# A change to a kernel

A Trainium2 kernel in Tile for eight cores. Each change is traced through the code before it is run; then its result is given, and at the end why.

## The inputs

From the reference program:

~~~python
kernel_name = 'mk_early_fusion_d1_tok_img2048_r4_1f2298'
~~~

The reference program's inputs, by name, type and shape, before any split over the cores:

~~~text
x: bfloat16 [8, 256, 64, 2]
txt: bfloat16 [8, 128, 512]
L0_tok_log_dt: bfloat16 [256]
L0_tok_log_w_real: bfloat16 [256, 64]
L0_tok_w_imag: bfloat16 [256, 64]
L0_attn_W_to_kv: bfloat16 [128, 512]
L0_attn_W_compress: bfloat16 [64, 128]
L0_attn_ln_gamma: bfloat16 [64]
L0_attn_ln_beta: bfloat16 [64]
L0_attn_W_q_comp: bfloat16 [64, 64]
L0_attn_W_kv_comp: bfloat16 [128, 64]
L0_attn_W_comp2lat: bfloat16 [128, 64]
L0_attn_W_out_res: bfloat16 [512, 128]
L0_attn_b_out_res: bfloat16 [512]
L0_ffn_gate_weight: bfloat16 [8, 512]
L0_ffn_gate_w: bfloat16 [8, 352, 512]
L0_ffn_up_w: bfloat16 [8, 352, 512]
L0_ffn_down_w: bfloat16 [8, 512, 352]
L0_ffn_sh_gate_w: bfloat16 [704, 512]
L0_ffn_sh_up_w: bfloat16 [704, 512]
L0_ffn_sh_down_w: bfloat16 [512, 704]
~~~

## The kernel

This version passes the check below. Parts that the changes do not touch are left out, as marked.

~~~python
import math
import ml_dtypes
import numpy as np
from concourse import mybir
BF = mybir.dt.bfloat16
F32 = mybir.dt.float32
AF = mybir.ActivationFunctionType
ALU = mybir.AluOpType
AX = mybir.AxisListType
GROUPS = [list(range(8))]
ALL = ("core_a", "core_b", "hbm")
T = 384
TOK = 256
HS = 32
D = 512
F = 352
FS = 704
NE = 8
MAGIC = 12582912.0
# ... lines 20 to 35 left out
def _consts():
    c = {}
    lv = np.concatenate([8 * np.arange(8), np.arange(8), 64 * np.arange(8), [1]]).astype(np.float32)
    kx = np.zeros((98, 2, 25, 32), np.float32)
# ... lines 40 to 48 left out
    kx[96, 0, 24] = 0.25
# ... lines 50 to 77 left out
CB = {}
# ... lines 79 to 83 left out
def kernel(tc, ins, outs):
    nc = tc.nc
    out = outs[0]
    pe, act, dve, pool, sp = nc.tensor, nc.scalar, nc.vector, nc.gpsimd, nc.sync
    C = {k: nc.inline_tensor(v, name="cst_" + k) for k, v in _consts().items()}
    LNEXP = "natural_log_exp_and_others"
    with tc.sbuf_pool(name="sb", bufs=1) as sb, tc.psum_pool(name="ps", bufs=8) as pp:
        sa_cm = tc.tile_pool(name="sa", bufs=1)
        sa = sa_cm.__enter__()
        def st(shape, dt, name):
            return sb.tile(shape, dt, name=name)
        def sx(shape, dt, name, tag=None):
            return sa.tile(shape, dt, name=name, tag=tag or name)
        def ps(name, dt=F32, cols=None):
            cols = cols or (512 if dt == F32 else 1024)
            return pp.tile([128, cols], dt, name=name, tag="ps")
        act.preload_act_table_set(LNEXP)
        ldt = sx([32, 1], BF, "ldt")
# ... lines 102 to 109 stand in the diff
        sp.dma_start(out=kx[:].rearrange("p j f -> p (j f)"), in_=C["kx"][:, :])
        identf = sx([32, 32], F32, "identf")
        sp.dma_start(out=identf[:], in_=C["identf"][:, :])
        ident = st([128, 128], BF, "ident")
        sp.dma_start(out=ident[:], in_=C["ident"][:, :])
        xs = sx([128, 2, 64, 2], BF, "xs")
        xf = ins["x"][:, :, :, :].rearrange("(t c) h n r -> t (c h) (n r)", t=2)
        for t in range(2):
            sp.dma_start(out=xs[:, t].rearrange("p n r -> p (n r)"), in_=xf[t])
# ... lines 119 to 126 left out
        for t, nm in ((wg_n, "L0_ffn_gate_w"), (wu_n, "L0_ffn_up_w")):
# ... lines 128 to 132 left out
        sp.dma_start(out=wkv[:], in_=ins["L0_attn_W_to_kv"][:, :])
        wcp = sx([64, 128], BF, "wcp")
        sp.dma_start(out=wcp[:], in_=ins["L0_attn_W_compress"][:, :])
        cbt = st([128, CBW], BF, "cbt")
        sp.dma_start(out=cbt[:], in_=C["cb"][:, :])
        K_ = {n: cbt[:, a:b] for n, (a, b) in CB.items()}
        txn = sx([128, 512], BF, "txn")
        sp.dma_start(out=txn[:], in_=ins["txt"][0, :, :])
        wq = sx([64, 64], BF, "wq")
        sp.dma_start(out=wq[:], in_=ins["L0_attn_W_q_comp"][:, :])
        wkvc = sx([128, 64], BF, "wkvc")
        sp.dma_start(out=wkvc[:], in_=ins["L0_attn_W_kv_comp"][:, :])
        gb = sx([128, 2, 64], BF, "gb")
        for j, nm in enumerate(("L0_attn_ln_gamma", "L0_attn_ln_beta")):
            sp.dma_start(out=gb[:, j], in_=ins[nm][:].unsqueeze(0).to_broadcast([128, 64]))
        wc2 = sx([128, 64], BF, "wc2")
        sp.dma_start(out=wc2[:], in_=ins["L0_attn_W_comp2lat"][:, :])
        wor = sx([128, 4, 128], BF, "wor")
        sp.dma_start(out=wor[:], in_=ins["L0_attn_W_out_res"][:, :].rearrange("(a p) f -> p a f", p=128))
        wo = st([65, 512], BF, "wo")
# ... lines 153 to 159 stand in the diff
            act.activation(out=wr[:], in_=lwr[:], func=AF.Exp)
            dtp = sx([32, 1], F32, "dtp")
            dve.tensor_scalar(out=dtp[:], in0=dt_[:], scalar1=1.0 / (2 * math.pi), scalar2=None, op0=ALU.mult)
            def dup(ap, n=32):
# ... lines 164 to 169 stand in the diff
            mid = sx([32, 64], BF, "mid")
            dve.tensor_scalar(out=ph[:], in0=wim[:], scalar1=dtp[:, 0:1], scalar2=None, op0=ALU.mult)
            dve.tensor_copy(out=hi[:], in_=ph[:])
            act.copy(out=dd(A[0:32, :]), in_=dup(hi[:]))
            dve.tensor_tensor(out=r1[:], in0=ph[:], in1=hi[:], op=ALU.subtract)
# ... lines 175 to 200 stand in the diff
            act.activation(out=mgf[:, 0:512], in_=sga[:, 0:512], func=AF.Exp, scale=-1.0)
# ... lines 202 to 207 stand in the diff
                    dve.scalar_tensor_tensor(out=t2[:, j, a:b], in0=Rr[:, j, a:b], scalar=MAGIC, in1=x[j][:, 0:b - a],
                                             op0=ALU.subtract, op1=ALU.subtract)
            w2 = sx([32, 2, 64], F32, "w2")
            nat = sx([32, 2, 64, 2], F32, "nat")
            dve.tensor_tensor(out=w2[:, 0], in0=wr[0:32], in1=wr[0:32], op=ALU.mult)
            dve.tensor_tensor(out=w2[:, 1], in0=wim[0:32], in1=wim[0:32], op=ALU.mult)
            dve.tensor_tensor(out=w2[:, 0], in0=w2[:, 0], in1=w2[:, 1], op=ALU.add)
            dve.reciprocal(out=w2[:, 1], in_=w2[:, 0])
            dve.scalar_tensor_tensor(out=nat[:, 0], in0=dup(wr[0:32]), scalar=-1.0, in1=dup(w2[:, 1]), op0=ALU.mult, op1=ALU.mult)
            dve.scalar_tensor_tensor(out=nat[:, 1], in0=dup(wim[0:32]), scalar=-1.0, in1=dup(w2[:, 1]), op0=ALU.mult, op1=ALU.mult)
            iwp = ps("iwp")
            for j in range(2):
                pe.transpose(iwp[:, 32 * j:32 * j + 32], nat[:, j].rearrange("p n r -> p (n r)"), identf[:])
            iw = sx([128, 2, HS], F32, "iw")
            dve.tensor_copy(out=iw[:].rearrange("p a b -> p (a b)"), in_=iwp[:, 0:64])
            xd = sx([128, 2, 2, 64, 2], BF, "xd")
            for t in range(2):
# ... lines 225 to 231 stand in the diff
            for j in range(2):
                act.activation(out=sf[:, j, 0:512], in_=t2[:, j, 0:512], func=AF.Sin, scale=SC)
            act.activation(out=so[:], in_=t2[:, :, 768:800], func=AF.Sin, scale=SC)
            last_sin = act.activation(out=sf[:, :, 512:768], in_=t2[:, :, 512:768], func=AF.Sin, scale=SC)
            act.preload_act_table_set(LNEXP)
            cps = ps("cps", BF)
            for t in range(2):
                for r in range(2):
                    pe.transpose(cps[:, 256 * r + 128 * t:256 * r + 128 * t + 128], xd[:, t, r].rearrange("p n d -> p (n d)"), ident[:])
            cb = sx([128, 2, 8, HS], BF, "cb")
            act.copy(out=cb[:].rearrange("p a b c -> p (a b c)"), in_=cps[:, 0:512])
            sgu_o = sx([128, 8, 88], BF, "sgu_o")
# ... lines 244 to 256 left out
            gt_o = sx([128, 4, F], BF, "gt_o")
            ut_o = sx([128, 4, F], BF, "ut_o")
            for (src, dst) in ((wg_n, gt_o), (wu_n, ut_o)):
                for kk in range(2):
                    wp = ps("wp", BF)
                    for k2 in range(2):
                        k = 2 * kk + k2
                        for a, n in ((0, 128), (1, 128), (2, 96)):
                            pe.transpose(wp[:, F * k2 + 128 * a:F * k2 + 128 * a + n],
                                         src[0:n, a, 128 * k:128 * k + 128], ident[0:n, 0:n])
                    act.copy(out=dst[:, 2 * kk:2 * kk + 2, :], in_=wp[:, 0:2 * F].rearrange("p (k f) -> p k f", k=2))
            SGU = st([128, 8, 768], BF, "SGU")
            pool.memset(SGU[:, :, FS:768], 0.0)
            SGUv = SGU[:, :, 0:FS].rearrange("p k (r f) -> p k r f", r=NE)
# ... lines 271 to 281 stand in the diff
            pool.memset(sq64[0:64, :], 1.0 / 64)
            pool.memset(sq64[64:128, :], -1.0 / 64)
            mneg = st([128, 128], BF, "mneg")
            pool.memset(mneg[64:128, :], -1.0 / 64)
            SE = math.sqrt(1e-5)
# ... lines 287 to 292 left out
            vv = st([128, 3, 128], BF, "vv")
            pool.memset(vv[:, :, 64:128], 1.0)
            oT = st([65, T], BF, "oT")
# ... lines 296 to 324 left out
            dve.tensor_tensor(out=tg[:, :, 16:24], in0=s_[:, :, 16:24], in1=mg[:, 16:24].unsqueeze(1).to_broadcast([128, 2, 8, HS]), op=ALU.mult)
            tm = sx([128, 2, 2, HS], F32, "tm")
            dve.tensor_tensor(out=tm[:], in0=one[:].unsqueeze(2).to_broadcast([128, 2, 2, HS]),
                              in1=iw[:].unsqueeze(1).to_broadcast([128, 2, 2, HS]), op=ALU.mult)
            qq = sx([128, 2, HS], BF, "qq")
            dve.tensor_tensor(out=qq[:, 0], in0=tm[:, 0, 0], in1=tm[:, 1, 1], op=ALU.subtract)
            dve.tensor_tensor(out=qq[:, 1], in0=tm[:, 0, 1], in1=tm[:, 1, 0], op=ALU.add)
            dve.tensor_tensor(out=e2a[:, PA:8], in0=e2a[:, PA:8], in1=e2b[:, PA:8], op=ALU.add)
# ... lines 333 to 339 stand in the diff
            uv = sx([128, 2, 8, HS], BF, "uv")
            dve.tensor_tensor(out=uv[:, 0], in0=tu[:, 0, 0], in1=tu[:, 1, 1], op=ALU.subtract)
            dve.tensor_tensor(out=uv[:, 1], in0=tu[:, 0, 1], in1=tu[:, 1, 0], op=ALU.add)
            wccp = ps("wccp")
            for k in range(4):
                pe.matmul(wccp[:, 64 * k:64 * k + 64], lhsT=wkvC[:, 128 * k:128 * k + 128], rhs=wcpT[:], start=True, stop=True)
            act.copy(out=wccA[:, :, 0:64], in_=wccp[:, 0:256].rearrange("p (a b) -> p a b", a=4))
            qkvp = ps("qkvp")
            pe.matmul(qkvp[0:65, 0:128], lhsT=wqg[:], rhs=K_["rq"][0:64], start=True, stop=True)
            pe.matmul(qkvp[0:65, 128:448], lhsT=wkg[:], rhs=K_["rk"], start=True, stop=True)
# ... lines 350 to 354 left out
            gwT = st([128, 4, 8], BF, "gwT")
            act.copy(out=gwT[:].rearrange("p a b -> p (a b)"), in_=gwp[:, 0:32])
            wsp = ps("wsp")
            for k in range(4):
                o = slice(128 * k, 128 * k + 128)
                pe.matmul(wsp[:, o], lhsT=ident[:], rhs=wkv[:, o], start=True, stop=False)
                pe.matmul(wsp[:, o], lhsT=wor[:, k, :], rhs=ident[:], start=False, stop=True)
            wsum = sx([128, 512], BF, "wsum")
            act.copy(out=wsum[:], in_=wsp[:])
            hx = st([128, 4, 128], BF, "hx")
            txp = ps("txp", BF)
# ... lines 366 to 372 stand in the diff
                sh = [128, n, 8, h1 - h0]
                e.tensor_tensor(out=dst[:, k0:k1, :, h0:h1], in0=cb[:, j, :, h0:h1].unsqueeze(1).to_broadcast(sh),
                                in1=uv[:, j, k0:k1, h0:h1].unsqueeze(2).to_broadcast(sh), op=ALU.mult)
            snd = sx([128, 8, 4, HS], BF, "snd")
            e2f = e2a[:].rearrange("p a b h -> p (a b) h")
            g1v = g1[:].rearrange("p (k s) c h -> p s k c h", s=2)
            def g_half(hh):
                h0, h1 = 16 * hh, 16 * hh + 16
                gprod(pool, g2, 1, 0, PA, h0, h1)
                gprod(dve, g1, 0, 0, 8, h0, h1)
                gprod(dve, g2, 1, PA, 8, h0, h1)
                dve.tensor_tensor(out=g1[:, PA:8, :, h0:h1], in0=g1[:, PA:8, :, h0:h1], in1=g2[:, PA:8, :, h0:h1], op=ALU.subtract)
                dve.tensor_tensor(out=g1[:, 0:PA, :, h0:h1], in0=g1[:, 0:PA, :, h0:h1], in1=g2[:, 0:PA, :, h0:h1], op=ALU.subtract)
            def kp_half(hh):
                h0 = 16 * hh
                kp = ps("kp%d" % hh)
                for h in range(16):
                    for s in range(2):
                        pe.matmul(kp[64 * s:64 * s + 64, 32 * h:32 * h + 32], lhsT=e2f[:, :, h0 + h],
                                  rhs=g1v[:, s, :, :, h0 + h], start=True, stop=True)
                src = kp[:].rearrange("p (h k c) -> p c k h", h=16, k=4)
                if hh == 0:
                    act.copy(out=snd[:, :, :, 0:16], in_=src)
                else:
                    dve.tensor_copy(out=snd[:, 0:4, :, 16:32], in_=src[:, 0:4])
                    act.copy(out=snd[:, 4:8, :, 16:32], in_=src[:, 4:8])
            qk = st([128, 3, T], BF, "qk")
            mt = st([128, T], BF, "mt")
            def hpart(k, lo, n):
                if lo >= TOK:
                    return hx[:, k, lo - TOK:lo - TOK + n]
                return rcv[:, lo // HS:(lo + n) // HS, k, :]
            def norm_qkv(lo):
                n = 128
                sl_ = slice(lo, lo + n)
# ... lines 408 to 412 left out
                if lo >= TOK:
                    act.activation(out=hsq[:], in_=hx[:].rearrange("p k t -> p (k t)"), func=AF.Square, scale=SE)
                    hv = [hsq[:, 128 * k:128 * k + 128] for k in range(4)]
                else:
# ... lines 417 to 420 left out
                    hv = [hq[:, :, k, :] for k in range(4)]
# ... lines 422 to 438 left out
                pe.matmul(qp[:, 384:448], lhsT=ch[:, sl_], rhs=wqkv[:, 384:448], start=True, stop=True)
                dve.tensor_tensor(out=qk[:, 0:3, sl_], in0=qp[:, 0:384].rearrange("p (j t) -> p j t", j=3),
                                  in1=K_["cs3"].rearrange("p (j t) -> p j t", j=3)[:, :, sl_], op=ALU.mult)
                yield
                act.copy(out=vv[:, i, 0:64], in_=qp[:, 384:448])
                act.copy(out=mt[64:128, sl_], in_=ccp[64:128, 0:n])
                yield
            tx = norm_qkv(TOK)
            n0 = norm_qkv(0)
# ... lines 448 to 453 stand in the diff
            wom = sx([65, 1], F32, "wom")
# ... lines 455 to 475 stand in the diff
                wp = ps("wp", BF)
                for j in range(14):
                    jb = 14 * q + j
                    n = 64 if jb == 27 else 128
                    s__ = dnf[:, 128 * jb:128 * jb + 128] if jb < 22 else sd_n[:, 128 * (jb - 22):128 * (jb - 22) + n]
                    pe.transpose(wp[0:n, 64 * j:64 * j + 64], s__, ident[0:64, 0:64])
                if q == 0:
                    act.copy(out=dt_o[:, 0:14, :].rearrange("p a b -> p (a b)"), in_=wp[:, 0:896])
                else:
                    act.copy(out=dt_o[:, 14:27, :].rearrange("p a b -> p (a b)"), in_=wp[:, 0:832])
# ... lines 486 to 491 stand in the diff
            mx = st([128, 3], BF, "mx")
            def softmax_mx(i, s__):
                n = 128 * (i + 1)
                qi = qk[:, 0, 128 * i:n]
                pe.matmul(s__, lhsT=qi, rhs=qk[:, 1, 0:n], start=True, stop=False)
                pe.matmul(s__, lhsT=qi, rhs=qk[:, 2, 0:n], start=False, stop=False)
                pe.matmul(s__[:, n - 128:n], lhsT=ident[:], rhs=K_["mask"], start=False, stop=True)
                dve.tensor_reduce(out=mx[:, i:i + 1], in_=s__, axis=AX.X, op=ALU.max)
            def scores_t(j, t0, dst, first):
                for r in (1, 2):
                    pe.matmul(dst, lhsT=qk[:, r, 128 * j:128 * j + 128], rhs=qk[:, 0, t0:T if t0 else 128], start=(r == 1 and first), stop=False)
                if 128 * j >= t0:
                    o = 128 * j - t0
                    pe.matmul(dst[:, o:o + 128] if t0 == 0 else dst[:, 0:128], lhsT=K_["mask"], rhs=ident[:], start=False, stop=False)
            def minus_mx(i, dst, last):
                pe.matmul(dst, lhsT=mx[:, i:i + 1].to_broadcast([128, 128]), rhs=K_["nident"], start=False, stop=last)
            lns = st([128, 128], F32, "lns")
            rin = st([64, T], F32, "rin")
# ... lines 510 to 528 left out
            for k in range(4):
                o_ = hc0[:, 128 * k:128 * k + 128]
                pe.matmul(o_, lhsT=ident[:], rhs=hpart(k, 0, 128), start=(k == 0), stop=False)
                pe.matmul(o_, lhsT=mneg[64:128, :], rhs=mt[64:128, 0:128], start=False, stop=False)
            act.activation(out=lns[64:128, 0:128], in_=ov0[64:128, 0:128], func=AF.Ln)
            act.activation(out=rin[:, 0:128], in_=lns[64:128, 0:128], func=AF.Exp, scale=-1.0)
            next(n1)
            dve.tensor_tensor(out=oT[0:64, 0:128], in0=ov0[0:64, 0:128], in1=rin[:, 0:128], op=ALU.mult)
            for k in range(4):
                pe.matmul(hc0[:, 128 * k:128 * k + 128], lhsT=woc[:, 128 * k:128 * k + 128], rhs=oT[:, 0:128], start=False, stop=(k == 3))
            h20 = st([128, 512], BF, "h20")
# ... lines 540 to 545 stand in the diff
            v20 = st([128, 128], F32, "v20")
# ... lines 547 to 720 stand in the diff
~~~

## The check

Each version is built for the chip and then run in the instruction-level simulator with its race detector on. The run must end, and the outputs must be finite and agree with the reference within bounds. A version can fail by a data race, a semaphore race, a deadlock, NaN or inf, wrong values, a read of memory that it has not written, or a refusal by the build. The simulator fills memory that was never written with NaN and refuses most reads of bytes that still belong to an earlier tile. Tile gives a tile its slot at its first write; tiles of one tag take their slots in the order in which the code first writes them, while other ready work may be reordered; a deadlock over slots is found when the kernel is built.

## Change 1, to the kernel above

~~~diff
--- before.py
+++ after.py
@@ -102,8 +102,8 @@
         lwr = sx([32, 64], BF, "lwr")
         wim = sx([32, 64], BF, "wim")
         act.dma_start(out=ldt[:], in_=ins["L0_tok_log_dt"][:].rearrange("(p f) -> p f", f=1))
-        sp.dma_start(out=wim[:], in_=ins["L0_tok_w_imag"][:, :])
-        act.dma_start(out=lwr[:], in_=ins["L0_tok_log_w_real"][:, :])
+        sp.dma_start(out=lwr[:], in_=ins["L0_tok_log_w_real"][:, :])
+        act.dma_start(out=wim[:], in_=ins["L0_tok_w_imag"][:, :])
         kx = sx([98, 2, 25 * HS], BF, "kx", "kd")
         A = sx([98, 128], BF, "A")
         sp.dma_start(out=A[96:98, :], in_=C["r2"][:, :])
@@ -153,7 +153,7 @@
         sp.dma_start(out=wo[64:65, :], in_=ins["L0_attn_b_out_res"][:].rearrange("(p f) -> p f", p=1))
         gw_n = sx([8, 512], BF, "gw_n")
         sp.dma_start(out=gw_n[:], in_=ins["L0_ffn_gate_weight"][:, :])
-        with tc.manual_schedule(engines={mybir.EngineType.PE, mybir.EngineType.Activation, mybir.EngineType.DVE}):
+        with tc.manual_schedule(engines={mybir.EngineType.PE, mybir.EngineType.Activation, mybir.EngineType.DVE, mybir.EngineType.Pool}):
             dt_ = sx([32, 1], F32, "dt_")
             wr = sx([32, 64], F32, "wr")
             act.activation(out=dt_[:], in_=ldt[:], func=AF.Exp)
@@ -164,6 +164,13 @@
                 return ap.unsqueeze(2).to_broadcast([n, 64, 2])
             def dd(ap):
                 return ap.rearrange("p (n r) -> p n r", r=2)
+            S_ = sx([64, 128], BF, "S_")
+            sg = sx([32, 64], F32, "sg")
+            sh_ = sx([32, 64], BF, "sh_")
+            dve.tensor_scalar(out=sg[:], in0=wr[:], scalar1=dt_[:, 0:1], scalar2=None, op0=ALU.mult)
+            dve.tensor_copy(out=sh_[:], in_=sg[:])
+            act.copy(out=dd(S_[0:32, :]), in_=dup(sh_[:]))
+            dve.tensor_tensor(out=dd(S_[32:64, :]), in0=dup(sg[:]), in1=dup(sh_[:]), op=ALU.subtract)
             ph = sx([32, 64], F32, "ph")
             hi = sx([32, 64], BF, "hi")
             r1 = sx([32, 64], F32, "r1")
@@ -175,26 +182,15 @@
             dve.tensor_copy(out=mid[:], in_=r1[:])
             act.copy(out=dd(A[32:64, :]), in_=dup(mid[:]))
             dve.tensor_tensor(out=dd(A[64:96, :]), in0=dup(r1[:]), in1=dup(mid[:]), op=ALU.subtract)
-            S_ = sx([64, 128], BF, "S_")
-            sg = sx([32, 64], F32, "sg")
-            sh_ = sx([32, 64], BF, "sh_")
-            dve.tensor_scalar(out=sg[:], in0=wr[:], scalar1=dt_[:, 0:1], scalar2=None, op0=ALU.mult)
-            dve.tensor_copy(out=sh_[:], in_=sg[:])
-            act.copy(out=dd(S_[0:32, :]), in_=dup(sh_[:]))
-            dve.tensor_tensor(out=dd(S_[32:64, :]), in0=dup(sg[:]), in1=dup(sh_[:]), op=ALU.subtract)
             sga, sgk = ps("sga"), ps("sgk")
+            pe.matmul(sga[:, 0:512], lhsT=S_[:], rhs=kx[0:64, 0, 0:512], start=True, stop=True)
+            pe.matmul(sgk[:, 0:288], lhsT=S_[:], rhs=kx[0:64, 0, 512:800], start=True, stop=True)
             xa = [ps("xa0"), ps("xa1")]
             xk = [ps("xk0"), ps("xk1")]
             for j in range(2):
                 pe.matmul(xa[j][:, 0:512], lhsT=A[:], rhs=kx[:, j, 0:512], start=True, stop=True)
             for j in range(2):
                 pe.matmul(xk[j][:, 0:288], lhsT=A[:], rhs=kx[:, j, 512:800], start=True, stop=True)
-            pe.matmul(sga[:, 0:512], lhsT=S_[:], rhs=kx[0:64, 0, 0:512], start=True, stop=True)
-            pe.matmul(sgk[:, 0:288], lhsT=S_[:], rhs=kx[0:64, 0, 512:800], start=True, stop=True)
-            Rr = sx([128, 2, 800], F32, "Rr")
-            t2 = sx([128, 2, 800], F32, "t2")
-            act.activation(out=Rr[:, 1, 0:512], in_=xa[1][:, 0:512], func=AF.Copy, bias=MAGIC)
-            act.activation(out=Rr[:, 1, 512:800], in_=xk[1][:, 0:288], func=AF.Copy, bias=MAGIC)
             mg = sx([128, 24, HS], BF, "mg")
             mgo = sx([128, HS], F32, "mgo")
             mgf = mg[:].rearrange("p l h -> p (l h)")
@@ -202,6 +198,10 @@
             act.activation(out=mgf[:, 512:768], in_=sgk[:, 0:256], func=AF.Exp, scale=-1.0)
             act.activation(out=mgo[:], in_=sgk[:, 256:288], func=AF.Exp, scale=-1.0)
             act.preload_act_table(AF.Sin)
+            Rr = sx([128, 2, 800], F32, "Rr", "rg")
+            t2 = sx([128, 2, 800], F32, "t2")
+            act.activation(out=Rr[:, 1, 0:512], in_=xa[1][:, 0:512], func=AF.Copy, bias=MAGIC)
+            act.activation(out=Rr[:, 1, 512:800], in_=xk[1][:, 0:288], func=AF.Copy, bias=MAGIC)
             for (x, a, b) in ((xa, 0, 512), (xk, 512, 800)):
                 dve.tensor_scalar(out=Rr[:, 0, a:b], in0=x[0][:, 0:b - a], scalar1=MAGIC, scalar2=None, op0=ALU.add)
                 for j in range(2):
@@ -225,7 +225,7 @@
                 for r in range(2):
                     pool.tensor_scalar(out=xd[:, t, r], in0=xs[:, t, :, r].unsqueeze(2).to_broadcast([128, 64, 2]),
                                        scalar1=2.0, scalar2=None, op0=ALU.mult)
-            s_ = sx([128, 2, 24, HS], BF, "s_")
+            s_ = sx([128, 2, 24, HS], BF, "s_", "stu")
             so = sx([128, 2, HS], F32, "so")
             sf = s_[:].rearrange("p j l h -> p j (l h)")
             SC = -2 * math.pi
@@ -271,11 +271,6 @@
             GT = st([128, 4, NE, F], BF, "GT")
             UT = st([128, 4, NE, F], BF, "UT")
             DT = st([128, 8, 28, 64], BF, "DT")
-            with tc.collective(replica_groups=GROUPS, shared_outs=[SGUv, GT[:]], sems=2, stream="w0") as cc:
-                for i, (o_, i_) in enumerate(((SGUv, sgu_o[:]), (GT[:], gt_o[:]))):
-                    inc = cc.remote_dma_broadcast_einops(o_, i_, remote_sem=cc.sems[i], repeat="R p k f -> S p k R f")
-                    cc.wait_inc(cc.sems[i], inc, acquire=[o_])
-            w0_trig = cc.last_trigger
             o512 = st([128, 128], BF, "o512")
             pool.memset(o512[:], 1.0 / 512)
             sq64 = st([128, 64], BF, "sq64")
@@ -333,7 +328,11 @@
             dve.tensor_tensor(out=e2a[:, 0:PA], in0=e2a[:, 0:PA], in1=e2b[:, 0:PA], op=ALU.add)
             wkvC = sx([128, 512], BF, "wkvC")
             dve.tensor_scalar(out=wkvC[:], in0=wkv[:], scalar1=kvm[:, 0:1], scalar2=None, op0=ALU.add)
-            tu = sx([128, 2, 2, 8, HS], BF, "tu")
+            with tc.collective(replica_groups=GROUPS, shared_outs=[SGUv, GT[:, 0:2]], sems=2, stream="w0") as cc:
+                for i, (o_, i_) in enumerate(((SGUv, sgu_o[:]), (GT[:, 0:2], gt_o[:, 0:2]))):
+                    inc = cc.remote_dma_broadcast_einops(o_, i_, remote_sem=cc.sems[i], repeat="R p k f -> S p k R f")
+                    cc.wait_inc(cc.sems[i], inc, acquire=[o_])
+            tu = sx([128, 2, 2, 8, HS], BF, "tu", "stu")
             for y in range(2):
                 dve.tensor_tensor(out=tu[:, y], in0=tg[:, :, 16:24],
                                   in1=qq[:, y].unsqueeze(1).unsqueeze(1).to_broadcast([128, 2, 8, HS]), op=ALU.mult)
@@ -366,7 +365,7 @@
             for k in range(4):
                 pe.transpose(txp[:, 128 * k:128 * k + 128], txn[:, 128 * k:128 * k + 128], ident[:])
             act.copy(out=hx[:].rearrange("p k t -> p (k t)"), in_=txp[:, 0:512])
-            g1 = sx([128, 8, 8, HS], BF, "g1")
+            g1 = sx([128, 8, 8, HS], BF, "g1", "rg")
             g2 = sx([128, 8, 8, HS], BF, "g2", "eg")
             def gprod(e, dst, j, k0, k1, h0, h1):
                 n = k1 - k0
@@ -448,6 +447,9 @@
             n1 = norm_qkv(128)
             g_half(0)
             kp_half(0)
+            g_half(1)
+            kp_half(1)
+            next(tx)
             wop = ps("wop")
             pe.matmul(wop[0:64, :], lhsT=wc2[:], rhs=wsum[:], start=True, stop=True)
             act.copy(out=wo[0:64, :], in_=wop[0:64, :])
@@ -455,21 +457,16 @@
             woj = sx([65, 512], BF, "woj", "jk")
             act.activation(out=woj[:], in_=wo[:], func=AF.Copy, scale=-1.0 / D, accum_out=wom[:])
             next(tx)
-            g_half(1)
+            next(tx)
             woc = st([65, 512], BF, "woc")
             dve.tensor_scalar(out=woc[:], in0=wo[:], scalar1=wom[:, 0:1], scalar2=None, op0=ALU.add)
-            kp_half(1)
-            next(tx)
-            next(tx)
             rcv = st([128, 8, 4, HS], BF, "rcv")
-            with tc.issue_after(w0_trig.ins):
-                with tc.collective(replica_groups=GROUPS, shared_outs=[rcv[:]], sems=1, stream="tok") as cc:
-                    inc = cc.remote_dma_broadcast_einops(
-                        rcv[:].rearrange("p r k h -> p r (k h)"), snd[:].rearrange("p c k h -> p c (k h)"),
-                        remote_sem=cc.sems[0], rearrange="R p S f -> S p R f")
-                    cc.wait_inc(cc.sems[0], inc, acquire=[rcv[:]])
-                    tok_trig = cc.last_trigger
-            dt_o = sx([128, 28, 64], BF, "dt_o", "kd")
+            with tc.collective(replica_groups=GROUPS, shared_outs=[rcv[:]], sems=1, stream="tok") as cc:
+                inc = cc.remote_dma_broadcast_einops(
+                    rcv[:].rearrange("p r k h -> p r (k h)"), snd[:].rearrange("p c k h -> p c (k h)"),
+                    remote_sem=cc.sems[0], rearrange="R p S f -> S p R f")
+                cc.wait_inc(cc.sems[0], inc, acquire=[rcv[:]])
+            dt_o = st([128, 28, 64], BF, "dt_o")
             pool.memset(dt_o[64:128, 27, :], 0.0)
             dnf = dn_n[:].rearrange("p e f -> p (e f)")
             for q in range(2):
@@ -486,6 +483,13 @@
                     act.copy(out=dt_o[0:64, 27, :], in_=wp[0:64, 832:896])
             for _ in tx:
                 pass
+            with tc.collective(replica_groups=GROUPS, shared_outs=[GT[:, 2:4], UT[:], DT[:, :, 14:28]], sems=3, stream="w1") as cc:
+                for i, (o_, i_, pat) in enumerate((
+                        (GT[:, 2:4], gt_o[:, 2:4], "R p k f -> S p k R f"),
+                        (UT[:], ut_o[:], "R p k f -> S p k R f"),
+                        (DT[:, :, 14:28].rearrange("p r j h -> p r (j h)"), dt_o[:, 14:28].rearrange("p j h -> p (j h)"), "R p f -> S p R f"))):
+                    inc = cc.remote_dma_broadcast_einops(o_, i_, remote_sem=cc.sems[i], repeat=pat)
+                    cc.wait_inc(cc.sems[i], inc, acquire=[o_])
             hs = st([128, 4, TOK], BF, "hs")
             for k in range(4):
                 pool.tensor_copy(out=hs[:, k].rearrange("p (r h) -> p r h", r=8), in_=rcv[:, :, k, :])
@@ -540,6 +544,8 @@
             hq0 = st([128, 512], BF, "hq0")
             act.activation(out=hq0[:], in_=hc0[:], func=AF.Square)
             dve.tensor_copy(out=h20[:], in_=hc0[:])
+            s12 = [ps("s1"), ps("s2")]
+            softmax_mx(1, s12[0][:, 0:256])
             vq0 = ps("vq0")
             for k in range(4):
                 pe.matmul(vq0[:, 0:128], lhsT=o512[:], rhs=hq0[:, 128 * k:128 * k + 128], start=(k == 0), stop=(k == 3))
@@ -547,174 +553,214 @@
             rs0 = st([128, 128], BF, "rs0")
             act.activation(out=v20[:], in_=vq0[:, 0:128], func=AF.Ln, bias=e10[:, 1:2])
             act.activation(out=rs0[:], in_=v20[:], func=AF.Exp, scale=-0.5)
+            softmax_mx(2, s12[1][:, 0:384])
             act.preload_act_table_set("exp_and_others")
             x20 = st([128, 4, 128], BF, "x20")
             dve.tensor_tensor(out=x20[:], in0=h20[:].rearrange("p (k t) -> p k t", k=4), in1=rs0[:].unsqueeze(1).to_broadcast([128, 4, 128]), op=ALU.mult)
-        with tc.issue_after(tok_trig.ins):
-            with tc.collective(replica_groups=GROUPS, shared_outs=[UT[:], DT[:]], sems=2, stream="w1") as cc:
-                for i, (o_, i_, pat) in enumerate((
-                        (UT[:], ut_o[:], "R p k f -> S p k R f"),
-                        (DT[:].rearrange("p r j h -> p r (j h)"), dt_o[:].rearrange("p j h -> p (j h)"), "R p f -> S p R f"))):
-                    inc = cc.remote_dma_broadcast_einops(o_, i_, remote_sem=cc.sems[i], repeat=pat)
-                    cc.wait_inc(cc.sems[i], inc, acquire=[o_])
-        sa_cm.__exit__(None, None, None)
-        lb_cm = tc.tile_pool(name="lb", bufs=1, reuse_waits="tile")
-        lb = lb_cm.__enter__()
-        fw_cm = tc.tile_pool(name="fw", bufs=3)
-        fw = fw_cm.__enter__()
-        wbb = lb.tile([128, NE, T], BF, name="wbb")
-        at = lb.tile([128, 28, T], BF, name="at")
-        def router(i0, m, x):
-            r = range(m)
-            lp = ps("lp")
-            for i in r:
-                for k in range(4):
-                    pe.matmul(lp[:, 8 * i:8 * i + 8], lhsT=x[:, k, 128 * i:128 * i + 128], rhs=gwT[:, k, :], start=(k == 0), stop=(k == 3))
-            nm = "%d" % i0
-            lg = st([128, m, 8], F32, "lg" + nm)
-            dve.tensor_copy(out=lg[:].rearrange("p a b -> p (a b)"), in_=lp[:, 0:8 * m])
-            m8 = st([128, m, 8], F32, "m8" + nm)
-            for i in r:
-                dve.max(out=m8[:, i], in_=lg[:, i])
-            le = st([128, m, 8], F32, "le" + nm)
-            sh = [128, m, 8]
-            dve.tensor_tensor(out=le[:], in0=lg[:], in1=m8[:, :, 0:1].to_broadcast(sh), op=ALU.subtract)
-            last = act.activation(out=le[:], in_=le[:], func=AF.Exp)
-            ls = st([128, m], F32, "ls" + nm)
-            dve.tensor_reduce(out=ls[:], in_=le[:], axis=AX.X, op=ALU.add)
-            dve.reciprocal(out=ls[:], in_=ls[:])
-            mk = st([128, m, 8], F32, "mk" + nm)
-            dve.tensor_tensor(out=mk[:], in0=lg[:], in1=m8[:, :, 1:2].to_broadcast(sh), op=ALU.is_ge)
-            dve.tensor_tensor(out=mk[:], in0=mk[:], in1=le[:], op=ALU.mult)
-            wm = st([128, m, 8], BF, "wm" + nm)
-            dve.tensor_tensor(out=wm[:], in0=mk[:], in1=ls[:].unsqueeze(2).to_broadcast(sh), op=ALU.mult)
-            wtp2 = ps("wtp2", BF)
-            for i in r:
-                pe.transpose(wtp2[0:8, 128 * i:128 * i + 128], wm[:, i, :], ident[:])
-            wT = st([8, 128 * m], BF, "wT" + nm)
-            dve.tensor_copy(out=wT[:], in_=wtp2[0:8, 0:128 * m])
-            wdr = nc.dram_tensor("wdr" + nm, [8, 128 * m], BF)
-            sp.dma_start(out=wdr[:, :], in_=wT[:])
-            sp.dma_start(out=wbb[:, :, 128 * i0:128 * (i0 + m)], in_=wdr[:, :].unsqueeze(0).to_broadcast([128, NE, 128 * m]))
-            return last
-        router(0, 1, x20)
-        N1 = TOK
-        s12 = [ps("s1"), ps("s2")]
-        softmax_mx(1, s12[0][:, 0:256])
-        softmax_mx(2, s12[1][:, 0:384])
-        sTa, sTb = ps("sTa"), ps("sTb")
-        scores_t(0, 128, sTa[:, 0:256], True)
-        scores_t(1, 128, sTa[:, 256:512], False)
-        for r in (1, 2):
-            pe.matmul(sTb[:, 0:128], lhsT=qk[:, r, 256:384], rhs=qk[:, 0, 256:384], start=(r == 1), stop=False)
-        pe.matmul(sTb[:, 0:128], lhsT=K_["mask"], rhs=ident[:], start=False, stop=False)
-        for j in range(2):
-            minus_mx(1, sTa[:, 256 * j:256 * j + 128], False)
-        for j in range(2):
-            minus_mx(2, sTa[:, 256 * j + 128:256 * j + 256], j == 1)
-        minus_mx(2, sTb[:, 0:128], True)
-        pTa = st([128, 512], BF, "pTa")
-        pTb = st([128, 128], BF, "pTb")
-        act.activation(out=pTa[:], in_=sTa[:], func=AF.Exp, scale=0.125)
-        act.activation(out=pTb[:], in_=sTb[:, 0:128], func=AF.Exp, scale=0.125)
-        ov = ps("ov")
-        for j in range(2):
-            pe.matmul(ov[:, 0:256], lhsT=vv[:, j, :], rhs=pTa[:, 256 * j:256 * j + 256], start=(j == 0), stop=False)
-        pe.matmul(ov[:, 128:256], lhsT=vv[:, 2, :], rhs=pTb[:], start=False, stop=True)
-        dve.reciprocal(out=rin[:, 128:T], in_=ov[64:128, 0:256])
-        dve.tensor_tensor(out=oT[0:64, 128:T], in0=ov[0:64, 0:256], in1=rin[:, 128:T], op=ALU.mult)
-        h21 = st([128, 4, N1], BF, "h21")
-        hq1 = st([128, 4, N1], BF, "hq1")
-        for kk in range(2):
-            hc = ps("hc")
-            for k2 in range(2):
-                k = 2 * kk + k2
-                o_ = hc[:, 256 * k2:256 * k2 + 256]
-                pe.matmul(o_[:, 0:128], lhsT=ident[:], rhs=hpart(k, 128, 128), start=(k2 == 0), stop=False)
-                pe.matmul(o_[:, 128:256], lhsT=ident[:], rhs=hpart(k, 256, 128), start=False, stop=False)
-                pe.matmul(o_, lhsT=mneg[64:128, :], rhs=mt[64:128, 128:T], start=False, stop=False)
-            for k2 in range(2):
-                k = 2 * kk + k2
-                pe.matmul(hc[:, 256 * k2:256 * k2 + 256], lhsT=woc[:, 128 * k:128 * k + 128], rhs=oT[:, 128:T], start=False, stop=(k2 == 1))
-            hv = hc[:].rearrange("p (k t) -> p k t", k=2)
-            dve.tensor_copy(out=h21[:, 2 * kk:2 * kk + 2, :], in_=hv)
-            pool.tensor_tensor(out=hq1[:, 2 * kk:2 * kk + 2, :], in0=h21[:, 2 * kk:2 * kk + 2, :], in1=h21[:, 2 * kk:2 * kk + 2, :], op=ALU.mult)
-        vq1 = ps("vq1")
-        for k in range(4):
-            pe.matmul(vq1[:, 0:N1], lhsT=o512[:], rhs=hq1[:, k, :], start=(k == 0), stop=(k == 3))
-        vq1s = st([128, N1], F32, "vq1s")
-        dve.tensor_copy(out=vq1s[:], in_=vq1[:, 0:N1])
-        v21 = st([128, N1], F32, "v21")
-        rs1 = st([128, N1], BF, "rs1")
-        x21 = st([128, 4, N1], BF, "x21")
-        gtf = GT[:].rearrange("p k r f -> p k (r f)")
-        utf = UT[:].rearrange("p k r f -> p k (r f)")
-        order = list(range(22, 28)) + list(range(22))
-        def wts(jb, k, up):
-            if jb >= 22:
-                return SGU[:, (4 if up else 0) + k, 128 * (jb - 22):128 * (jb - 22) + 128]
-            return (utf if up else gtf)[:, k, 128 * jb:128 * jb + 128]
-        def gate_up(bank, jbs, x, n):
-            for up in range(2):
-                for q, jb in enumerate(jbs):
-                    o = 256 * up + n * q
+            sTa, sTb = ps("sTa"), ps("sTb")
+            scores_t(0, 128, sTa[:, 0:256], True)
+            scores_t(1, 128, sTa[:, 256:512], False)
+            for r in (1, 2):
+                pe.matmul(sTb[:, 0:128], lhsT=qk[:, r, 256:384], rhs=qk[:, 0, 256:384], start=(r == 1), stop=False)
+            pe.matmul(sTb[:, 0:128], lhsT=K_["mask"], rhs=ident[:], start=False, stop=False)
+            sa_cm.__exit__(None, None, None)
+            lb_cm = tc.tile_pool(name="lb", bufs=1, reuse_waits="tile")
+            lb = lb_cm.__enter__()
+            fw_cm = tc.tile_pool(name="fw", bufs=3)
+            fw = fw_cm.__enter__()
+            wbb = lb.tile([128, NE, T], BF, name="wbb")
+            at = lb.tile([128, 28, T], BF, name="at")
+            N1 = TOK
+            def router(i0, m, x):
+                r = range(m)
+                lp = ps("lp")
+                for i in r:
                     for k in range(4):
-                        pe.matmul(bank[:, o:o + n], lhsT=wts(jb, k, up), rhs=x[:, k, :], start=(k == 0), stop=(k == 3))
-        def scale_w(e, jb, t0, t1):
-            e0, e1 = 128 * jb // F, (128 * jb + 127) // F
-            cut = F * e1 - 128 * jb if e1 > e0 else 128
-            for a, b, x in {128: [(0, 128, e0)], 96: [(0, 96, e0), (96, 128, e1)], 64: [(0, 64, e0), (64, 128, e1)],
-                            32: [(0, 32, e0), (32, 64, e1), (64, 128, e1)]}[cut]:
-                e.tensor_tensor(out=at[a:b, jb, t0:t1], in0=at[a:b, jb, t0:t1], in1=wbb[a:b, x, t0:t1], op=ALU.mult)
-        fo = lb.tile([128, 3, 512], BF, name="fo")
-        fin = lb.tile([128, 3, 8, 512], BF, name="fin")
-        def down(pi, i, a, b):
-            y = ps("y")
-            yv = y[:, 0:b - a].rearrange("p (r h) -> p r h", h=64)
-            tk = slice(128 * i, 128 * i + 128)
-            for k in range(a // 128, b // 128):
-                pe.matmul(y[:, 128 * k - a:128 * k - a + 128], lhsT=hx[:, k, :] if i == 2 else hs[:, k, tk], rhs=ident[:], start=(k == a // 128), stop=False)
-            pe.matmul(y[:, 0:b - a], lhsT=oT[:, tk], rhs=wo[:, a:b], start=False, stop=False)
-            for idx, jb in enumerate(order):
-                n = 64 if jb == 27 else 128
-                pe.matmul(yv, lhsT=at[0:n, jb, tk], rhs=DT[0:n, a // 64:b // 64, jb, :], start=False, stop=(idx == 27))
-            (act.copy if pi == 2 else dve.tensor_copy)(out=fo[:, i, a:b], in_=y[:, 0:b - a])
-            with tc.collective(replica_groups=GROUPS, shared_outs=[fin[:, i, :, a:b]], sems=1, stream="o%d" % pi) as cc:
-                inc = cc.remote_dma_broadcast_einops(fin[:, i, :, a:b], fo[:, i, a:b], remote_sem=cc.sems[0], repeat="R p f -> S p R f")
-                cc.wait_inc(cc.sems[0], inc, acquire=[fin[:, i, :, a:b]])
-            sp.dma_start(out=out[:, tk, a:b].rearrange("r p d -> p r d"), in_=fin[:, i, :, a:b])
-        for u in range(14):
-            jbs = order[2 * u:2 * u + 2]
-            gu = ps("gu")
-            gate_up(gu, jbs, x20, 128)
-            th = fw.tile([128, 256], BF, name="th")
-            last = act.activation(out=th[:], in_=gu[:, 0:256], func=AF.Tanh, scale=0.5)
-            sg_ = fw.tile([128, 256], BF, name="sg_")
-            dve.scalar_tensor_tensor(out=sg_[:], in0=th[:], scalar=1.0, in1=gu[:, 0:256], op0=ALU.add, op1=ALU.mult)
-            dve.scalar_tensor_tensor(out=at[:, jbs[0]:jbs[0] + 2, 0:128], in0=sg_[:].rearrange("p (j t) -> p j t", j=2), scalar=0.5,
-                                     in1=gu[:, 256:512].rearrange("p (j t) -> p j t", j=2), op0=ALU.mult, op1=ALU.mult)
-            for jb in jbs:
-                if jb < 22:
-                    scale_w(pool, jb, 0, 128)
-        with tc.issue_after(last.ins):
+                        pe.matmul(lp[:, 8 * i:8 * i + 8], lhsT=x[:, k, 128 * i:128 * i + 128], rhs=gwT[:, k, :], start=(k == 0), stop=(k == 3))
+                nm = "%d" % i0
+                lg = st([128, m, 8], F32, "lg" + nm)
+                dve.tensor_copy(out=lg[:].rearrange("p a b -> p (a b)"), in_=lp[:, 0:8 * m])
+                m8 = st([128, m, 8], F32, "m8" + nm)
+                for i in r:
+                    dve.max(out=m8[:, i], in_=lg[:, i])
+                le = st([128, m, 8], F32, "le" + nm)
+                sh = [128, m, 8]
+                dve.tensor_tensor(out=le[:], in0=lg[:], in1=m8[:, :, 0:1].to_broadcast(sh), op=ALU.subtract)
+                act.activation(out=le[:], in_=le[:], func=AF.Exp)
+                ls = st([128, m], F32, "ls" + nm)
+                dve.tensor_reduce(out=ls[:], in_=le[:], axis=AX.X, op=ALU.add)
+                dve.reciprocal(out=ls[:], in_=ls[:])
+                mk = st([128, m, 8], F32, "mk" + nm)
+                dve.tensor_tensor(out=mk[:], in0=lg[:], in1=m8[:, :, 1:2].to_broadcast(sh), op=ALU.is_ge)
+                dve.tensor_tensor(out=mk[:], in0=mk[:], in1=le[:], op=ALU.mult)
+                wm = st([128, m, 8], BF, "wm" + nm)
+                dve.tensor_tensor(out=wm[:], in0=mk[:], in1=ls[:].unsqueeze(2).to_broadcast(sh), op=ALU.mult)
+                yield
+                wtp2 = ps("wtp2", BF)
+                for i in r:
+                    pe.transpose(wtp2[0:8, 128 * i:128 * i + 128], wm[:, i, :], ident[:])
+                wT = st([8, 128 * m], BF, "wT" + nm)
+                dve.tensor_copy(out=wT[:], in_=wtp2[0:8, 0:128 * m])
+                wdr = nc.dram_tensor("wdr" + nm, [8, 128 * m], BF)
+                sp.dma_start(out=wdr[:, :], in_=wT[:])
+                sp.dma_start(out=wbb[:, :, 128 * i0:128 * (i0 + m)], in_=wdr[:, :].unsqueeze(0).to_broadcast([128, NE, 128 * m]))
+                yield
+            h21 = st([128, 4, N1], BF, "h21")
+            hq1 = st([128, 4, N1], BF, "hq1")
+            hcs = []
+            def hc_pre(kk):
+                hc = ps("hc")
+                hcs.append(hc)
+                for k2 in range(2):
+                    k = 2 * kk + k2
+                    o_ = hc[:, 256 * k2:256 * k2 + 256]
+                    pe.matmul(o_[:, 0:128], lhsT=ident[:], rhs=hpart(k, 128, 128), start=(k2 == 0), stop=False)
+                    pe.matmul(o_[:, 128:256], lhsT=ident[:], rhs=hpart(k, 256, 128), start=False, stop=False)
+                    pe.matmul(o_, lhsT=mneg[64:128, :], rhs=mt[64:128, 128:T], start=False, stop=False)
+            def hc_post(kk):
+                for k2 in range(2):
+                    k = 2 * kk + k2
+                    pe.matmul(hcs[kk][:, 256 * k2:256 * k2 + 256], lhsT=woc[:, 128 * k:128 * k + 128], rhs=oT[:, 128:T], start=False, stop=(k2 == 1))
+            def hc_out(kk):
+                dve.tensor_copy(out=h21[:, 2 * kk:2 * kk + 2, :], in_=hcs[kk][:].rearrange("p (k t) -> p k t", k=2))
+                act.activation(out=hq1[:, 2 * kk:2 * kk + 2, :], in_=hcs[kk][:].rearrange("p (k t) -> p k t", k=2), func=AF.Square)
+            gtf = GT[:].rearrange("p k r f -> p k (r f)")
+            utf = UT[:].rearrange("p k r f -> p k (r f)")
+            order = list(range(22, 28)) + list(range(14, 22)) + list(range(14))
+            def wts(jb, k, up):
+                if jb >= 22:
+                    return SGU[:, (4 if up else 0) + k, 128 * (jb - 22):128 * (jb - 22) + 128]
+                return (utf if up else gtf)[:, k, 128 * jb:128 * jb + 128]
+            def gate_up(bank, jbs, x):
+                for up in range(2):
+                    for q, jb in enumerate(jbs):
+                        o = 256 * up + 128 * q
+                        for k in range(4):
+                            pe.matmul(bank[:, o:o + 128], lhsT=wts(jb, k, up), rhs=x[:, k, :], start=(k == 0), stop=(k == 3))
+            def scale_w(e, jb, t0, t1):
+                e0, e1 = 128 * jb // F, (128 * jb + 127) // F
+                cut = F * e1 - 128 * jb if e1 > e0 else 128
+                for a, b, x in {128: [(0, 128, e0)], 96: [(0, 96, e0), (96, 128, e1)], 64: [(0, 64, e0), (64, 128, e1)],
+                                32: [(0, 32, e0), (32, 64, e1), (64, 128, e1)]}[cut]:
+                    e.tensor_tensor(out=at[a:b, jb, t0:t1], in0=at[a:b, jb, t0:t1], in1=wbb[a:b, x, t0:t1], op=ALU.mult)
+            fo = lb.tile([128, 3, 512], BF, name="fo")
+            fin = lb.tile([128, 3, 8, 512], BF, name="fin")
+            def unit(i, u, x):
+                jbs = order[2 * u:2 * u + 2]
+                gu = ps("gu")
+                gate_up(gu, jbs, x)
+                dst = at[:, jbs[0]:jbs[0] + 2, 128 * i:128 * i + 128]
+                up_ = gu[:, 256:512].rearrange("p (j t) -> p j t", j=2)
+                sl = fw.tile([128, 256], BF, name="sl")
+                if i == 0:
+                    act.activation(out=sl[:], in_=gu[:, 0:256], func=AF.Tanh, scale=0.5)
+                    sg_ = fw.tile([128, 256], BF, name="sg_")
+                    dve.scalar_tensor_tensor(out=sg_[:], in0=sl[:], scalar=1.0, in1=gu[:, 0:256], op0=ALU.add, op1=ALU.mult)
+                    dve.scalar_tensor_tensor(out=dst, in0=sg_[:].rearrange("p (j t) -> p j t", j=2), scalar=0.5, in1=up_, op0=ALU.mult, op1=ALU.mult)
+                else:
+                    act.activation(out=sl[:], in_=gu[:, 0:256], func=AF.Silu)
+                    dve.tensor_tensor(out=dst, in0=up_, in1=sl[:].rearrange("p (j t) -> p j t", j=2), op=ALU.mult)
+            def scale_unit(e, i, u):
+                jb = order[2 * u]
+                if jb >= 22:
+                    return
+                e0, e1 = 128 * jb // F, (128 * jb + 255) // F
+                if e0 == e1:
+                    sl_ = slice(128 * i, 128 * i + 128)
+                    e.tensor_tensor(out=at[:, jb:jb + 2, sl_], in0=at[:, jb:jb + 2, sl_],
+                                    in1=wbb[:, e0, sl_].unsqueeze(1).to_broadcast([128, 2, 128]), op=ALU.mult)
+                else:
+                    for j in (jb, jb + 1):
+                        scale_w(e, j, 128 * i, 128 * i + 128)
+            def down(pi, i, a, b):
+                y = ps("y")
+                yv = y[:, 0:b - a].rearrange("p (r h) -> p r h", h=64)
+                tk = slice(128 * i, 128 * i + 128)
+                for k in range(a // 128, b // 128):
+                    pe.matmul(y[:, 128 * k - a:128 * k - a + 128], lhsT=hx[:, k, :] if i == 2 else hs[:, k, tk], rhs=ident[:], start=(k == a // 128), stop=False)
+                pe.matmul(y[:, 0:b - a], lhsT=oT[:, tk], rhs=wo[:, a:b], start=False, stop=False)
+                for idx, jb in enumerate(order):
+                    if idx in (14, 24):
+                        yield
+                    n = 64 if jb == 27 else 128
+                    pe.matmul(yv, lhsT=at[0:n, jb, tk], rhs=DT[0:n, a // 64:b // 64, jb, :], start=False, stop=(idx == 27))
+                (act.copy if pi in (0, 2) else dve.tensor_copy)(out=fo[:, i, a:b], in_=y[:, 0:b - a])
+                with tc.collective(replica_groups=GROUPS, shared_outs=[fin[:, i, :, a:b]], sems=1, stream="o%d" % pi) as cc:
+                    inc = cc.remote_dma_broadcast_einops(fin[:, i, :, a:b], fo[:, i, a:b], remote_sem=cc.sems[0], repeat="R p f -> S p R f")
+                    cc.wait_inc(cc.sems[0], inc, acquire=[fin[:, i, :, a:b]])
+                sp.dma_start(out=out[:, tk, a:b].rearrange("r p d -> p r d"), in_=fin[:, i, :, a:b])
+            r0 = router(0, 1, x20)
+            next(r0)
+            for j in range(2):
+                minus_mx(1, sTa[:, 256 * j:256 * j + 128], False)
+            for j in range(2):
+                minus_mx(2, sTa[:, 256 * j + 128:256 * j + 256], j == 1)
+            minus_mx(2, sTb[:, 0:128], True)
+            unit(0, 0, x20)
+            pTa = st([128, 512], BF, "pTa")
+            pTb = st([128, 128], BF, "pTb")
+            act.activation(out=pTa[:], in_=sTa[:], func=AF.Exp, scale=0.125)
+            act.activation(out=pTb[:], in_=sTb[:, 0:128], func=AF.Exp, scale=0.125)
+            unit(0, 1, x20)
+            ov = ps("ov")
+            for j in range(2):
+                pe.matmul(ov[:, 0:256], lhsT=vv[:, j, :], rhs=pTa[:, 256 * j:256 * j + 256], start=(j == 0), stop=False)
+            pe.matmul(ov[:, 128:256], lhsT=vv[:, 2, :], rhs=pTb[:], start=False, stop=True)
+            hc_pre(0)
+            hc_pre(1)
+            next(r0)
+            unit(0, 2, x20)
+            dve.reciprocal(out=rin[:, 128:T], in_=ov[64:128, 0:256])
+            dve.tensor_tensor(out=oT[0:64, 128:T], in0=ov[0:64, 0:256], in1=rin[:, 128:T], op=ALU.mult)
+            unit(0, 3, x20)
+            unit(0, 4, x20)
+            hc_post(0)
+            hc_post(1)
+            unit(0, 5, x20)
+            scale_unit(pool, 0, 3)
+            with tc.collective(replica_groups=GROUPS, shared_outs=[DT[:, :, 0:14]], sems=1, stream="w2") as cc:
+                inc = cc.remote_dma_broadcast_einops(DT[:, :, 0:14].rearrange("p r j h -> p r (j h)"), dt_o[:, 0:14].rearrange("p j h -> p (j h)"),
+                                                     remote_sem=cc.sems[0], repeat="R p f -> S p R f")
+                cc.wait_inc(cc.sems[0], inc, acquire=[DT[:, :, 0:14]])
+            hc_out(0)
+            hc_out(1)
+            unit(0, 6, x20)
+            unit(0, 7, x20)
+            vq1 = ps("vq1")
+            for k in range(4):
+                pe.matmul(vq1[:, 0:N1], lhsT=o512[:], rhs=hq1[:, k, :], start=(k == 0), stop=(k == 3))
+            vq1s = st([128, N1], F32, "vq1s")
+            dve.tensor_copy(out=vq1s[:], in_=vq1[:, 0:N1])
+            v21 = st([128, N1], F32, "v21")
+            rs1 = st([128, N1], BF, "rs1")
+            x21 = st([128, 4, N1], BF, "x21")
+            for u in range(8, 14):
+                unit(0, u, x20)
+                scale_unit(pool if u % 2 == 0 else dve, 0, u - 4)
+            for u in range(10, 14):
+                scale_unit(pool if u % 2 == 0 else dve, 0, u)
             act.preload_act_table_set(LNEXP)
             act.activation(out=v21[:], in_=vq1s[:], func=AF.Ln, bias=e10[:, 1:2])
             act.activation(out=rs1[:], in_=v21[:], func=AF.Exp, scale=-0.5)
-        dve.tensor_tensor(out=x21[:], in0=h21[:], in1=rs1[:].unsqueeze(1).to_broadcast([128, 4, N1]), op=ALU.mult)
-        down(0, 0, 0, 512)
-        last = router(1, 2, x21)
-        with tc.issue_after(last.ins):
+            dve.tensor_tensor(out=x21[:], in0=h21[:], in1=rs1[:].unsqueeze(1).to_broadcast([128, 4, N1]), op=ALU.mult)
+            d0 = down(0, 0, 0, 512)
+            next(d0)
+            r1_ = router(1, 2, x21)
+            next(r1_)
             act.preload_act_table(AF.Silu)
-            for jb in order:
-                gu = ps("gu")
-                gate_up(gu, [jb], x21, N1)
-                sl = fw.tile([128, N1], BF, name="sl")
-                act.activation(out=sl[:], in_=gu[:, 0:256], func=AF.Silu)
-                dve.tensor_tensor(out=at[:, jb, 128:T], in0=gu[:, 256:512], in1=sl[:], op=ALU.mult)
-                if jb < 22:
-                    scale_w(dve, jb, 128, T)
-        down(1, 1, 0, 512)
-        down(2, 2, 0, 256)
-        down(3, 2, 256, 512)
+            next(d0)
+            next(r1_)
+            for _ in d0:
+                pass
+            for i in (1, 2):
+                x = x21[:, :, 128 * i - 128:128 * i]
+                for u in range(14):
+                    unit(i, u, x)
+                    if u >= 1:
+                        scale_unit(dve, i, u - 1)
+                scale_unit(dve, i, 13)
+                for pc in ([(1, 1, 0, 512)] if i == 1 else [(2, 2, 0, 256), (3, 2, 256, 512)]):
+                    for _ in down(*pc):
+                        pass
         fw_cm.__exit__(None, None, None)
         lb_cm.__exit__(None, None, None)
~~~

### Trace

1. The diff, hunk by hunk.
 - `lwr` and `wim` swap DMA queues.
 - `manual_schedule` gains Pool.
 - The `S_`/`sg`/`sh_` block and the `sga`/`sgk` matmuls move ahead of `A`.
 - The `Rr` copies move behind the Sin preload. `Rr` takes tag "rg" (shared with `g1`), and `s_` takes "stu" (shared with `tu`).
 - w0 moves down and carries `SGUv` and `GT[:, 0:2]`.
 - `g_half(1)`, `kp_half(1)` and the first `next(tx)` move before `wop`.
 - The tok collective loses `issue_after`, and `dt_o` moves from `sa` tag "kd" to `sb`.
 - w1 moves before `hs` with `GT[:, 2:4]`, `UT`, `DT[:, :, 14:28]`.
 - Scores move up. The FFN becomes `unit`/`scale_unit`, with generators for `router` and `down`. w2 carries `DT[:, :, 0:14]`. The tail enters the manual schedule.

2. Front end. `lwr` and `wim` are each written once before `wr` and `ph` read them. `S_` rows 0:32 are written by act and 32:64 by dve, both before the `sga` matmul reads `S_[:]`. All of `wr`, `dt_` and `kx` have earlier writers. The Exp readers of `sga`/`sgk` precede `preload_act_table(AF.Sin)`. The moved instructions behind it are `AF.Copy`; the Trainium skill (ScalarE: Activation LUTs) says that cheap functions such as copy are in every set. Six banks are held here (sga, sgk, xa0, xa1, xk0, xk1), followed by `iwp` and `cps`: eight at most.

3. Can "rg" block? `Rr` is 2*800*4 = 6400 bytes and `g1` is 8*8*32*2 = 4096. The printed readers of `Rr` are the `t2` instructions on dve, long before `gprod(dve, g1, ...)`. No printed later line reads `Rr`, so the release precedes the new write.

4. Can "stu" block or expose stale data? `tu` (2048 bytes) takes the slot of `s_` (3072). `tu` is computed from `tg` and `qq`, not from `s_`. The last printed reader of `s_` is the `tg[:, :, 16:24]` product on dve, earlier in the same order. Other readers lie in lines 296 to 324, which are left out but also precede `tu`. Nothing after `tu` names `s_`.

5. `dt_o`. Pool zeroes `[64:128, 27]`; act writes 0:14, 14:27 and `[0:64, 27]`. That covers all 28 blocks before w1 sends 14:28. w2 sends 0:14 after `sa` has closed; is the source then gone? `dt_o` is now `st`, so it stays in `sb`. `sb` grows by 28*64*2 = 3584 bytes while `sa` shrinks by 384 + 4096 + 2048.

6. The gather targets. `GT` k 0:2 comes from w0 and k 2:4 from w1. `DT` j 14:28 comes from w1 and 0:14 from w2. `UT` is whole in w1, `SGUv` in w0, and the columns 704:768 keep the pool memset. Together every byte arrives once. `DT[:, :, 14:28]` flattens to 14*64 = 896 per rank, matching `dt_o[:, 14:28]`. Each `wait_inc` acquires its own slice and uses its own semaphore (`cc.sems[i]`, 2, 3 and 1 of them, separate streams).

7. Generator counts. `tx` is advanced three times before the draining loop in both versions, so no exhaustion appears. The first advance now precedes `woj`, whose tag "jk" may have another user; the tags in lines 408 to 412 are left out. Printed `n1` ends at `next(n1)` before `oT`; the old tail never advanced it again and yet used `qk`, `vv` and `mt` for 128:256. So these are written by then, and the new `softmax_mx(1)`, placed after that point, reads written `qk`. `softmax_mx(2)` needs columns 256:384, written by the drained `tx`.

8. Pool is now in program order. Does a Pool wait come ahead of work that it needs? Order: e2b products in the hidden part, w0, `gprod(pool, ...)`, tok, the `dt_o` memset, w1, the `hs` copies, `scale_unit(pool, 0, 3)`, w2. w0 needs `sgu_o` and `gt_o` from act copies far earlier. tok needs `snd` from both `kp_half` calls. w1 needs `dt_o`, `ut_o`, `gt_o`, all earlier. Every core runs the same sequence, so each wait is met by work that stands earlier on every core. The removed `issue_after` ordering of w0, tok and w1 is replaced by that program order.

9. `sa` closes before `wbb`, `at`, `fo`, `fin` are opened in `lb`. Later reads: `ident`, `cbt`, `hx`, `hs`, `gwT`, `wo`, `woc`, `mneg`, `dt_o`, `vv` are all `st`. `gt_o` and `ut_o` are sent by w1 before the close, and with `reuse_waits="tile"` the first write of a tile of `lb` on their bytes waits on them.

10. FFN indices. `order` pairs: u=0 is 22,23; u=2 is 26,27; u=3 is 14,15; u=6 is 20,21; u=7 is 0,1; u=13 is 12,13. All adjacent, so `at[:, jbs[0]:jbs[0] + 2]` is right. Token block 0 scaling: u=3 by pool, then u-4 for 8..13 gives 4..9, then 10..13. Complete, each once and after its `unit`. Blocks 1 and 2: u-1 for 1..13, then 13. jb=14: 1792//352 = 5 and 2047//352 = 5, one instruction. jb=16: 2048//352 = 5, 2303//352 = 6, so `scale_w` per block, cut 64 for 16. Right values.

11. `wbb`. Columns 0:128 are written in the second `next(r0)`, before `scale_unit(pool, 0, 3)`; 128:384 in the second `next(r1_)`, before block 1. `down` yields at idx 14 and 24 and is drained for all four pieces, so each `fo` copy and output DMA runs. When `d0` reads jb 0:14 at idx 14, w2 has been acquired.

12. PSUM. Around the attention tail the live banks are `sTa`, `sTb`, `gu`, then `ov`, two `hc`, `wtp2`, `gu`: below eight, each freed by an earlier instruction than the next claim. In `hc_pre` only the first matmul starts; the Trainium skill (PSUM) says it clears the whole bank's bits, so the other columns overwrite and then accumulate. `hc_out` has dve and act reading one bank; Tile orders same-bank accesses of two engines. In `unit`, dve has one PSUM input per instruction, and Pool touches only `at` and `wbb`.

13. Tables. Tanh and router Exp run under `exp_and_others`; Square is issued there too, as `hq0`'s Square already runs beside Ln. Ln, Exp and router 1's Exp follow the LNEXP preload; Silu is preloaded after the first `next(r1_)`, which holds that Exp.

14. Weighing. No certain fault appears. The riskiest access is the write of `at` over `sa` bytes while w1 may still be sending; the wait of `at` for the users of its own bytes and the earlier issue of w1 close it. What remains open are the hidden tags around `hsq` and `woj`, and the stream budget. A pass is expected.

Verdict before the run: it passes the check (chance of passing: 73 in 100).

### Result

The version passed the check.

## Why change 1 passed

A near version deadlocked:

~~~text
concourse.bass_interp.DeadlockException: Deadlock detected!
Core 0, ins I-705, BassTilePoolBoundary (release boundary of pool sa) from kernel.py::566 deadlocked waiting for instruction I-913, InstRemoteDMABroadcastHostgenTriggerAnt from kernel.py::722 to complete in instruction I-705
Core 0, ins I-705, BassTilePoolBoundary (release boundary of pool sa) from kernel.py::566 deadlocked waiting for instruction I-2063, BassTileRelease from test.py::544 to start in instruction I-705
[cut]
~~~

From that version to this one:

~~~diff
--- before.py
+++ after.py
@@ -199,5 +199,5 @@
             act.activation(out=mgo[:], in_=sgk[:, 256:288], func=AF.Exp, scale=-1.0)
             act.preload_act_table(AF.Sin)
-            Rr = sx([128, 2, 800], F32, "Rr")
+            Rr = sx([128, 2, 800], F32, "Rr", "rg")
             t2 = sx([128, 2, 800], F32, "t2")
             act.activation(out=Rr[:, 1, 0:512], in_=xa[1][:, 0:512], func=AF.Copy, bias=MAGIC)
@@ -226,5 +226,5 @@
                     pool.tensor_scalar(out=xd[:, t, r], in0=xs[:, t, :, r].unsqueeze(2).to_broadcast([128, 64, 2]),
                                        scalar1=2.0, scalar2=None, op0=ALU.mult)
-            s_ = sx([128, 2, 24, HS], BF, "s_")
+            s_ = sx([128, 2, 24, HS], BF, "s_", "stu")
             so = sx([128, 2, HS], F32, "so")
             sf = s_[:].rearrange("p j l h -> p j (l h)")
@@ -333,5 +333,5 @@
                     inc = cc.remote_dma_broadcast_einops(o_, i_, remote_sem=cc.sems[i], repeat="R p k f -> S p k R f")
                     cc.wait_inc(cc.sems[i], inc, acquire=[o_])
-            tu = sx([128, 2, 2, 8, HS], BF, "tu")
+            tu = sx([128, 2, 2, 8, HS], BF, "tu", "stu")
             for y in range(2):
                 dve.tensor_tensor(out=tu[:, y], in0=tg[:, :, 16:24],
@@ -366,5 +366,5 @@
                 pe.transpose(txp[:, 128 * k:128 * k + 128], txn[:, 128 * k:128 * k + 128], ident[:])
             act.copy(out=hx[:].rearrange("p k t -> p (k t)"), in_=txp[:, 0:512])
-            g1 = sx([128, 8, 8, HS], BF, "g1")
+            g1 = sx([128, 8, 8, HS], BF, "g1", "rg")
             g2 = sx([128, 8, 8, HS], BF, "g2", "eg")
             def gprod(e, dst, j, k0, k1, h0, h1):
@@ -467,5 +467,5 @@
                     remote_sem=cc.sems[0], rearrange="R p S f -> S p R f")
                 cc.wait_inc(cc.sems[0], inc, acquire=[rcv[:]])
-            dt_o = sx([128, 28, 64], BF, "dt_o", "kd")
+            dt_o = st([128, 28, 64], BF, "dt_o")
             pool.memset(dt_o[64:128, 27, :], 0.0)
             dnf = dn_n[:].rearrange("p e f -> p (e f)")
~~~

The weak point is the w2 broadcast. It reads `dt_o[:, 0:14]` but is written after `sa_cm.__exit__(None, None, None)`, and on Pool, in manual order, it follows `scale_unit(pool, 0, 3)`. That instruction reads `at` and `wbb`, tiles of pool `lb`, which is opened after `sa` closes.

`dt_o = st([128, 28, 64], BF, "dt_o")` keeps the source in `sb`, so closing `sa` need not wait for w2. The rule, from the message: a pool's release boundary waits for the remaining users and releases of its tiles.

In the near version `dt_o` was `sx(..., "kd")`, a tile of `sa`. Its run stopped at I-705, "release boundary of pool sa", waiting for remote broadcast trigger I-913 to complete and for I-2063, a `BassTileRelease`, to start. I-913 is w2: counted from the hunk headers of change 1, `kernel.py::566` is `sa_cm.__exit__(None, None, None)` and `kernel.py::722` is w2's call of `remote_dma_broadcast_einops`, and the near version has the same line numbers. I-2063 is likely the release of `dt_o`; the message names no tile. The return leg of the cycle is cut off, but likely runs through tiles of `lb` or `fw`, the pools opened after `sa` closes: they wait for the boundary, `scale_unit(pool, 0, 3)` on Pool waits for work that uses them, and w2 stands behind it on Pool.

In the old kernel `dt_o` was also in `sa`, but its only send, in w1, stood before `sa_cm.__exit__`. No user of a later pool stood ahead of that send in the code. The tags "rg" and "stu" likely only make room for the 3584 bytes moved to `sb`; not run separately.

On a chip. No chip run of this version is shown, and a pass in the simulator leaves that open.

The trace in hindsight. The forecast was right. Step 5 decided it: it asked about w2 sending after `sa` has closed and closed the question with `dt_o` being `st`. It treated this as a lost source; the near run shows that the fault there is a deadlock at the pool boundary. Step 14 ranked the write of `at` during w1 as riskiest, while the near run broke at the later broadcast. Steps 4 and 7 leaned on left-out lines, step 9 took the effect of `reuse_waits="tile"` from its name, and step 13 guessed that Square is available under `exp_and_others`. Step 8 checked the Pool order of the sends but did not ask whether a pool boundary waits for one of them. The pass settles the open doubts about the hidden tags of `hsq` and `woj` and about the stream count, in the simulator only.

To carry over. When a send is moved below the exit of the pool that holds its source, check that the source tile lives in a pool that stays open; otherwise the release boundary can wait for a send that itself stands behind users of the next pool.
